# A change to a kernel

A Trainium2 kernel in Tile. Each change is traced through the code before it is run; then its result is given, and at the end why.

## The inputs

From the reference program:

~~~python
kernel_name = 'mk_seq_preln_d1_jaxref_r8_6f34af'
~~~

The reference program's inputs, by name, type and shape:

~~~text
L0_attn_x: float32 [4, 512, 256]
L0_attn_W_in: float32 [256, 256]
L0_attn_b_in: float32 [256]
L0_attn_W_gx: float32 [8, 32, 16]
L0_attn_b_gx: float32 [8, 16]
L0_attn_W_ga: float32 [8, 32, 16]
L0_attn_b_ga: float32 [8, 16]
L0_attn_a_real: float32 [128]
L0_attn_a_imag: float32 [128]
L0_attn_W_out: float32 [256, 256]
L0_attn_b_out: float32 [256]
L0_ffn_gate_w: float32 [32, 256]
L0_ffn_w11: float32 [32, 128, 256]
L0_ffn_w33: float32 [32, 128, 256]
L0_ffn_w22: float32 [32, 256, 128]
L0_ffn_sw1: float32 [256, 256]
L0_ffn_sw2: float32 [256, 256]
L0_ffn_sw3: float32 [256, 256]
~~~

## The kernel

This version passes the check below.

~~~python
import math
from contextlib import ExitStack
import concourse.bass as bass
import concourse.tile as tile
from concourse import mybir
from concourse.masks import make_identity
from concourse._compat import with_exitstack
F32 = mybir.dt.float32
I32 = mybir.dt.int32
AF = mybir.ActivationFunctionType
ALU = mybir.AluOpType
AX = mybir.AxisListType
ET = mybir.EngineType
PSUM = bass.MemoryType.PSUM
DRAM = bass.MemoryType.DRAM
SYNC_DEP = mybir.DependencyInfo(mybir.DependencyClass.Sync, mybir.DependencyReason.DATA)
P = 128
B, T, D = 4, 512, 256
KC = D // P
E, INTER = 32, 128
NSH = 2
G, TOPK_G, TOPK = 8, 4, 6
EPG = E // G
ROUTE_SCALE = 2.5
NT = T // P
EC = 4
CH = 32
NCH = T // CH
LN_EPS = 1e-5
TWO_PI = 2.0 * math.pi
MAGIC = 1.5 * 2.0**23
C_BIN, C_BGX, C_BGA, C_AR, C_AI, C_BOUT, NVEC = 0, 2, 3, 4, 5, 6, 8
BPG = 4
NG = B // BPG
CAP = BPG * T
ROWS = E * CAP
NTILE = (TOPK * CAP - E) // P + E
NTILE += NTILE % 2
W_COL, D_COL, ROW = D, D + E, D + 2 * E
NPART = TOPK + 1
FAR = 1048576.0
@with_exitstack
def kernel_body(ctx, tc, x, w_in, w_gx, w_ga, vecs, w_out, gate, w11, w33, w22, sw1, sw3, sw2, out):
    nc = tc.nc
    V, A, PE, GP, SP = nc.vector, nc.scalar, nc.tensor, nc.gpsimd, nc.sync
    const = ctx.enter_context(tc.tile_pool(name="const", bufs=1))
    wts = ctx.enter_context(tc.tile_pool(name="wts", bufs=1))
    dram = ctx.enter_context(tc.tile_pool(name="dram", bufs=1, space=DRAM))
    stage = ctx.enter_context(ExitStack())
    tmp = stage.enter_context(tc.tile_pool(name="tmp", bufs=1))
    small = stage.enter_context(tc.tile_pool(name="small", bufs=1))
    ps_a = stage.enter_context(tc.tile_pool(name="ps_a", bufs=4, space=PSUM))
    ps_x = stage.enter_context(tc.tile_pool(name="ps_x", bufs=2, space=PSUM))
    ps_s = stage.enter_context(tc.tile_pool(name="ps_s", bufs=2, space=PSUM))
    def load_x(b):
        t = tmp.tile([P, KC, T], F32, tag="x", name=f"x_{b}", bufs=3)
        SP.dma_start(out=t, in_=x[:, b])
        return t
    xs = {0: load_x(0)}
    vec = const.tile([P, NVEC], F32, name="vec")
    SP.dma_start(out=vec, in_=vecs)
    bout = const.tile([1, D], F32, name="bout")
    SP.dma_start(out=bout.rearrange("o (c p) -> o c p", p=P), in_=vecs[:, C_BOUT:].rearrange("(o p) c -> o c p", o=1),
                 allow_slow_non_contiguous=True)
    win_sb = const.tile([P, KC, D], F32, name="win_sb")
    SP.dma_start(out=win_sb, in_=w_in.rearrange("(k p) m -> p k m", p=P))
    nh, hi, hj = w_gx.shape
    hpk = nh // KC
    gws = []
    for name, w in (("wgx_sb", w_gx), ("wga_sb", w_ga)):
        t = const.tile([P, KC, hpk * hj], F32, name=name)
        GP.memset(t, 0.0)
        wv = w.rearrange("(k h) i j -> h i k j", k=KC)
        for h in range(hpk):
            SP.dma_start(out=t[h * hi : (h + 1) * hi, :, h * hj : (h + 1) * hj], in_=wv[h])
        gws.append(t)
    wgx_sb, wga_sb = gws
    xs[1] = load_x(1)
    wout_sb = const.tile([P, KC, D], F32, name="wout_sb")
    SP.dma_start(out=wout_sb, in_=w_out.rearrange("(k p) m -> p k m", p=P))
    gate_sb = const.tile([P, KC, E], F32, name="gate_sb")
    SP.dma_start(out=gate_sb, in_=gate)
    s1 = wts.tile([P, NSH, KC, INTER], F32, name="s1")
    s3 = wts.tile([P, NSH, KC, INTER], F32, name="s3")
    s2 = wts.tile([P, NSH, D], F32, name="s2")
    for t, s in ((s1, sw1), (s3, sw3), (s2, sw2)):
        SP.dma_start(out=t, in_=s)
    ident = const.tile([P, P], F32, name="ident")
    make_identity(nc, ident)
    ones = const.tile([P, P], F32, name="ones")
    V.memset(ones, 1.0)
    def column(name, value):
        t = const.tile([P, 1], F32, name=name)
        V.memset(t, value)
        return t
    eps, magic, halfpi, one = column("eps", LN_EPS), column("magic", MAGIC), column("halfpi", math.pi / 2), column("one", 1.0)
    keep = const.tile([P, T], F32, name="keep")
    V.memset(keep, 1.0)
    V.memset(keep.rearrange("p (c s) -> p c s", s=CH)[:, :, 0:1], 0.0)
    minus = const.tile([P, P], F32, name="minus")
    V.memset(minus, -1.0)
    before = const.tile([P, P], F32, name="before")
    GP.affine_select(out=before, in_=minus, pattern=[[1, P]], compare_op=ALU.is_gt, fill=0.0, base=0, channel_multiplier=-1)
    part = const.tile([P, 1], F32, name="part")
    GP.iota(part, pattern=[[0, 1]], base=0, channel_multiplier=1, allow_small_or_imprecise_dtypes=True)
    enum = const.tile([P, E], F32, name="enum")
    GP.iota(enum, pattern=[[1, E]], base=0, channel_multiplier=0, allow_small_or_imprecise_dtypes=True)
    left = const.tile([1, NT, E], F32, name="left")
    GP.iota(left, pattern=[[0, NT], [-CAP, E]], base=ROWS, channel_multiplier=0, allow_small_or_imprecise_dtypes=True)
    grp = const.tile([P, NT, G + 8 - TOPK_G], F32, name="grp")
    V.memset(grp, -1.0)
    cand = const.tile([P, NT, E + 8 - TOPK], F32, name="cand")
    V.memset(cand, -100.0)
    xg = dram.tile([ROWS, ROW], F32, name="xg")
    zz = dram.tile([NPART * CAP, D], F32, name="zz")
    blank = const.tile([P, ROW], F32, name="blank")
    V.memset(blank, 0.0)
    V.memset(blank[:, D_COL:], FAR)
    fill = SP.dma_start(out=xg.rearrange("(e c) d -> c e d", c=CAP)[:P], in_=blank.unsqueeze(1).to_broadcast([P, E, ROW]))
    puts = []
    sums = []
    def unordered(inst, earlier, key):
        if earlier:
            tc.declare_no_dep(inst.ins, group=key, reason="rows are distinct")
        tc.add_to_no_dep_group(key, inst.ins)
        earlier.append(inst)
    def after(inst, others):
        for o in others:
            tc.add_manual_dep(inst.ins, o.ins.name, SYNC_DEP, reason="rows of a table")
    w13 = wts.tile([P, E, KC, 2, INTER], F32, name="w13")
    w2 = wts.tile([P, E, D], F32, name="w2")
    for c in range(E // EC):
        cut = slice(c * EC, (c + 1) * EC)
        for e in range(c * EC, (c + 1) * EC):
            SP.dma_start(out=w13[:, e, :, 0], in_=w11[:, e])
            SP.dma_start(out=w13[:, e, :, 1], in_=w33[:, e])
        SP.dma_start(out=w2[:, cut], in_=w22[:, cut])
    aim = const.tile([P, 1], F32, name="aim")
    V.tensor_scalar(aim, vec[:, C_AI : C_AI + 1], 1.0 / TWO_PI, None, ALU.mult)
    ar = vec[:, C_AR : C_AR + 1]
    sp_u = const.tile([P, 1], F32, name="sp_u")
    V.scalar_tensor_tensor(sp_u, ar, -1.0, ar, ALU.mult, ALU.max)
    A.activation(sp_u, sp_u, AF.Exp, scale=-1.0)
    sp_s = const.tile([P, 1], F32, name="sp_s")
    V.tensor_scalar(sp_s, sp_u, 2.0, None, ALU.add)
    V.reciprocal(sp_s, sp_s)
    V.tensor_mul(sp_s, sp_s, sp_u)
    sp_q = const.tile([P, 1], F32, name="sp_q")
    V.tensor_mul(sp_q, sp_s, sp_s)
    sp_p = const.tile([P, 1], F32, name="sp_p")
    V.memset(sp_p, 1.0 / 17.0)
    for n in (15, 13, 11, 9, 7, 5, 3, 1):
        V.tensor_scalar(sp_p, sp_p, sp_q, 1.0 / n, ALU.mult, ALU.add)
    V.tensor_mul(sp_p, sp_p, sp_s)
    sp_m = const.tile([P, 1], F32, name="sp_m")
    V.tensor_scalar(sp_m, ar, 0.0, None, ALU.max)
    V.scalar_tensor_tensor(sp_m, sp_p, 2.0, sp_m, ALU.mult, ALU.add)
    hlog = const.tile([P, 1], F32, name="hlog")
    V.tensor_scalar(hlog, sp_m, -4.0, None, ALU.mult)
    glog = const.tile([P, 1], F32, name="glog")
    V.tensor_scalar(glog, sp_m, -8.0, None, ALU.mult)
    wneg_sb = const.tile([P, D], F32, name="wneg_sb")
    V.tensor_scalar(wneg_sb, wout_sb[:, 0], -1.0, None, ALU.mult)
    tokens = const.tile([P, B, NT], F32, name="tokens")
    GP.iota(tokens, pattern=[[T, B], [P - TOPK * CAP, NT]], base=-CAP, channel_multiplier=1,
            allow_small_or_imprecise_dtypes=True)
    def layernorm(dst, src, b, which):
        st = small.tile([P, NT, 6], F32, tag=f"st{which}", name=f"st{which}_{b}")
        mv = small.tile([P, NT, 2], F32, tag=f"mv{which}", name=f"mv{which}_{b}")
        rstd = small.tile([P, NT], F32, tag=f"rstd{which}", name=f"rstd{which}_{b}")
        off = small.tile([P, NT], F32, tag=f"off{which}", name=f"off{which}_{b}")
        for j in range(NT):
            V.bn_stats(st[:, j], src[j])
            V.bn_aggr(mv[:, j], st[:, j])
        A.activation(rstd, mv[:, :, 1], AF.Sqrt, bias=eps)
        V.reciprocal(rstd, rstd)
        V.scalar_tensor_tensor(off, mv[:, :, 0], -1.0, rstd, ALU.mult, ALU.mult)
        for j in range(NT):
            A.activation(dst[j], src[j], AF.Identity, scale=rstd[:, j : j + 1], bias=off[:, j : j + 1])
    def to_features(dst, src, b, which):
        for k in range(KC):
            pt = ps_a.tile([P, T], F32, tag="a", name=f"pt{which}_{b}_{k}")
            for j in range(NT):
                PE.transpose(pt[:, j * P : (j + 1) * P], src[j][:, k * P : (k + 1) * P], ident)
            A.copy(dst[:, k], pt)
    def gates(b):
        xb = xs[b]
        src = []
        for q in range(NT // 2):
            pt = ps_a.tile([P, 2, D], F32, tag="a", name=f"px_{b}_{q}")
            for i in range(2):
                j = 2 * q + i
                for k in range(KC):
                    PE.transpose(pt[:, i, k * P : (k + 1) * P], xb[:, k, j * P : (j + 1) * P], ident)
                src.append(pt[:, i])
        xnt = tmp.tile([P, NT, D], F32, tag="xnt", name=f"xnt_{b}")
        layernorm([xnt[:, j] for j in range(NT)], src, b, 1)
        xn = tmp.tile([P, KC, T], F32, tag="xn", name=f"xn_{b}")
        to_features(xn, [xnt[:, j] for j in range(NT)], b, 1)
        xh = tmp.tile([P, KC + 1, T], F32, tag="xh", name=f"xh_{b}", bufs=2)
        for m in range(KC):
            ph = ps_a.tile([P, T], F32, tag="a", name=f"ph_{b}_{m}")
            for k in range(KC):
                PE.matmul(ph, win_sb[:, k, m * P : (m + 1) * P], xn[:, k], start=(k == 0), stop=(k == KC - 1))
            A.activation(xh[:, 1 + m], ph, AF.Identity, bias=vec[:, C_BIN + m : C_BIN + m + 1])
        gx = tmp.tile([P, T], F32, tag="gx", name=f"gx_{b}", bufs=2)
        ga = tmp.tile([P, T], F32, tag="ga", name=f"ga_{b}", bufs=2)
        for g, w, col in ((ga, wga_sb, C_BGA), (gx, wgx_sb, C_BGX)):
            pg = ps_a.tile([P, T], F32, tag="a", name=f"pg_{b}_{col}")
            half = w.shape[2]
            for k in range(KC):
                PE.matmul(pg[k * half : (k + 1) * half], w[:, k], xh[:, 1 + k], start=True, stop=True)
            A.activation(g, pg, AF.Sigmoid, bias=vec[:, col : col + 1])
        A.activation(xh[:, 0], xh[:, 2], AF.Copy, scale=-1.0)
        return xh, gx, ga
    def core(b, xh, gx, ga):
        def t512(tag):
            return tmp.tile([P, T], F32, tag=tag, name=f"{tag}_{b}")
        def two(v):
            return v.unsqueeze(1).to_broadcast([P, 2, T])
        def sincos(s, c, turns, sign):
            A.activation(c, turns, AF.Abs)
            A.activation(c, c, AF.Sin, scale=-TWO_PI, bias=halfpi)
            A.activation(s, turns, AF.Sin, scale=sign * TWO_PI)
        th, kk, s, c = t512("th"), t512("kk"), t512("s"), t512("c")
        A.activation(th, ga, AF.Copy, scale=aim)
        A.activation(kk, th, AF.Identity, bias=magic)
        V.scalar_tensor_tensor(th, kk, MAGIC, th, ALU.subtract, ALU.subtract)
        ph = t512("ph")
        V.tensor_tensor_scan(ph, keep, th, 0.0, ALU.mult, ALU.add)
        phc = ph.rearrange("p (c s) -> p c s", s=CH)
        ck = small.tile([P, NCH], F32, tag="ck", name=f"ck_{b}")
        cs = small.tile([P, NCH], F32, tag="cs", name=f"cs_{b}")
        co = small.tile([P, NCH + 1], F32, tag="co", name=f"co_{b}")
        V.tensor_copy(cs, phc[:, :, CH - 1])
        V.tensor_scalar(ck, cs, MAGIC, MAGIC, ALU.add, ALU.subtract)
        V.tensor_sub(cs, cs, ck)
        V.memset(co[:, 0:1], 0.0)
        V.tensor_tensor_scan(co[:, 1:], keep[:, 1 : NCH + 1], cs, 0.0, ALU.mult, ALU.add)
        V.tensor_tensor(phc, phc, co[:, :NCH].unsqueeze(2).to_broadcast([P, NCH, CH]), ALU.add)
        A.activation(kk, ph, AF.Identity, bias=magic)
        V.scalar_tensor_tensor(ph, kk, MAGIC, ph, ALU.subtract, ALU.subtract)
        sincos(s, c, th, -1.0)
        sphi, cphi = t512("sphi"), t512("cphi")
        sincos(sphi, cphi, ph, 1.0)
        u, p = kk, th
        A.activation(u, ga, AF.Tanh, scale=hlog)
        A.activation(p, ga, AF.Exp, scale=glog)
        V.scalar_tensor_tensor(u, p, 1.0, u, ALU.add, ALU.mult)
        mag = ga
        A.activation(mag, u, AF.Identity, bias=one)
        V.scalar_tensor_tensor(u, u, 2.0, u, ALU.add, ALU.mult)
        nsq = p
        A.activation(nsq, u, AF.Square)
        r = ph
        V.scalar_tensor_tensor(r, u, 1.0, s, ALU.add, ALU.mult)
        V.scalar_tensor_tensor(s, r, 4.0, s, ALU.mult, ALU.mult)
        V.tensor_mul(r, r, c)
        V.scalar_tensor_tensor(nsq, nsq, 1e-30, s, ALU.max, ALU.add)
        A.activation(nsq, nsq, AF.Sqrt)
        V.scalar_tensor_tensor(s, s, 0.5, u, ALU.mult, ALU.subtract)
        V.tensor_add(s, s, nsq)
        w = tmp.tile([P, 3, T], F32, tag="w", name=f"w_{b}")
        A.activation(w[:, 0], s, AF.Sqrt, scale=0.5)
        A.activation(c, s, AF.Abs_reciprocal_sqrt, scale=0.5)
        V.tensor_mul(r, r, c)
        V.tensor_mul(c, w[:, 0], c)
        V.scalar_tensor_tensor(w[:, 1], c, 2.0, r, ALU.subtract, ALU.mult)
        V.tensor_mul(w[:, :2], w[:, :2], two(gx))
        A.activation(w[:, 2], w[:, 0], AF.Copy, scale=-1.0)
        v = tmp.tile([P, 2, T], F32, tag="v", name=f"v_{b}")
        y = tmp.tile([P, 2, T], F32, tag="y", name=f"y_{b}")
        V.tensor_mul(v, w[:, :2], two(cphi))
        V.tensor_mul(w[:, 1:], w[:, 1:], two(sphi))
        V.tensor_add(v, v, w[:, 1:])
        V.tensor_mul(y, xh[:, 1:], two(v[:, 0]))
        V.tensor_mul(v, xh[:, :2], two(v[:, 1]))
        V.tensor_add(y, y, v)
        g = tmp.tile([P, 2, T], F32, tag="v", name=f"g_{b}")
        for i in range(2):
            V.tensor_tensor_scan(g[:, i], mag, y[:, i], 0.0, ALU.mult, ALU.add)
        hc = tmp.tile([P, 3, T], F32, tag="w", name=f"hc_{b}")[:, :2]
        hs = tmp.tile([P, 2, T], F32, tag="y", name=f"hs_{b}")
        V.tensor_mul(hc, g, two(cphi))
        V.tensor_mul(hs, g, two(sphi))
        return hc, hs
    count = const.tile([P, E], F32, name="count")
    V.memset(count, 0.0)
    def route(b, xn2, row):
        def sm(tag, *shape, dt=F32):
            return small.tile([P, *shape], dt, tag=tag, name=f"{tag}_{b}")
        pl = ps_a.tile([P, NT, E], F32, tag="a", name=f"pl_{b}")
        for t in range(NT):
            for k in range(KC):
                PE.matmul(pl[:, t], xn2[:, k, t * P : (t + 1) * P], gate_sb[:, k], start=(k == 0), stop=(k == KC - 1))
        sc = sm("sc", NT, E)
        A.activation(sc, pl, AF.Sigmoid)
        V.tensor_reduce(grp[:, :, :G], sc.rearrange("p t (g e) -> p t g e", e=EPG), AX.X, ALU.max)
        top = sm("top", NT, 8)
        for t in range(NT):
            V.max(out=top[:, t], in_=grp[:, t])
        V.memset(top[:, :, TOPK_G:], -1.0)
        grep = sm("grep", NT, G + 8 - TOPK_G)
        for t in range(NT):
            V.match_replace(out=grep[:, t], in_to_replace=top[:, t], in_values=grp[:, t], imm_value=2.0)
        gout = sm("gout", NT, G)
        V.tensor_scalar(gout, grep[:, :, :G], 2.0, -4.0, ALU.is_lt, ALU.mult)
        for t in range(NT):
            V.tensor_tensor(cand[:, t, :E].rearrange("p (g e) -> p g e", e=EPG), sc[:, t].rearrange("p (g e) -> p g e", e=EPG),
                            gout[:, t].unsqueeze(2).to_broadcast([P, G, EPG]), ALU.add)
        top2 = sm("top2", NT, 8)
        for t in range(NT):
            V.max(out=top2[:, t], in_=cand[:, t])
        den = sm("den", NT)
        V.tensor_reduce(den, top2[:, :, :TOPK], AX.X, ALU.add)
        V.memset(top2[:, :, TOPK:], -100.0)
        crep = sm("crep", NT, E + 8 - TOPK)
        for t in range(NT):
            V.match_replace(out=crep[:, t], in_to_replace=top2[:, t], in_values=cand[:, t], imm_value=-2.0)
        sel = sm("sel", NT, E)
        V.tensor_scalar(sel, crep[:, :, :E], -2.0, None, ALU.is_equal)
        pr = ps_a.tile([P, NT, E], F32, tag="a", name=f"pr_{b}")
        PE.matmul(pr, ones[:1], left, start=True, stop=False)
        PE.matmul(pr, minus, count.unsqueeze(1).to_broadcast([P, NT, E]), start=False, stop=False)
        for t in range(NT - 1):
            PE.matmul(pr[:, t + 1 :], minus, sel[:, t : t + 1].to_broadcast([P, NT - 1 - t, E]), start=False, stop=False)
        PE.matmul(pr, before, sel, start=False, stop=True)
        v = sm("v", NT, E)
        V.tensor_tensor(v, pr, sel, ALU.mult)
        tv = sm("tv", NT, 8)
        for t in range(NT):
            V.max(out=tv[:, t], in_=v[:, t])
        pos = small.tile([P, NT, 8], I32, tag="pos", name=f"pos_{b}", bufs=2)
        V.tensor_scalar(pos, tv, -1.0, float(ROWS), ALU.mult, ALU.add)
        w = sm("w", NT, E)
        V.reciprocal(den, den)
        V.scalar_tensor_tensor(w, crep[:, :, :E], -2.0, sc, ALU.is_equal, ALU.mult)
        V.tensor_tensor(row[:, :, W_COL:D_COL], w, den.unsqueeze(2).to_broadcast([P, NT, E]), ALU.mult)
        ki = sm("ki", NT, E)
        V.tensor_tensor_scan(ki.rearrange("p t e -> p (t e)"), ones, sel.rearrange("p t e -> p (t e)"), 0.0, ALU.mult, ALU.add)
        V.scalar_tensor_tensor(row[:, :, D_COL:], ki, float(CAP), tokens[:, b].unsqueeze(2).to_broadcast([P, NT, E]),
                               ALU.mult, ALU.add)
        for t in range(NT):
            for k in range(TOPK):
                i = GP.indirect_dma_start(
                    out=xg[:, :], out_offset=bass.IndirectOffsetOnAxis(ap=pos[:, t, k : k + 1], axis=0),
                    in_=row[:, t], in_offset=None, bounds_check=ROWS - 1, oob_is_err=False)
                unordered(i, puts, "puts")
                after(i, [fill])
        more = sm("more", E)
        V.tensor_reduce(more, sel.rearrange("p t e -> p e t"), AX.X, ALU.add)
        V.tensor_tensor(count, count, more, ALU.add)
    def rest(b, hc, hs):
        xb = xs.pop(b)
        x1 = [ps_x.tile([P, 2, D], F32, tag="x1", name=f"x1_{b}_{q}") for q in range(NT // 2)]
        outs = [x1[j // 2][:, j % 2] for j in range(NT)]
        for j in range(NT):
            cut = slice(j * P, (j + 1) * P)
            for k in range(KC):
                PE.matmul(outs[j][:, k * P : (k + 1) * P], xb[:, k, cut], ident, start=(j % 2 == 0 and k == 0), stop=False)
            PE.matmul(outs[j], ones[:1], bout, start=False, stop=False)
        for j in range(NT):
            cut = slice(j * P, (j + 1) * P)
            PE.matmul(outs[j], hc[:, 0, cut], wout_sb[:, 0], start=False, stop=False)
            PE.matmul(outs[j], hc[:, 1, cut], wout_sb[:, 1], start=False, stop=False)
            PE.matmul(outs[j], hs[:, 0, cut], wout_sb[:, 1], start=False, stop=False)
            PE.matmul(outs[j], hs[:, 1, cut], wneg_sb, start=False, stop=(j % 2 == 1))
        row = tmp.tile([P, NT, ROW], F32, tag="row", name=f"row_{b}", bufs=2)
        layernorm([row[:, j, :D] for j in range(NT)], outs, b, 2)
        o = tmp.tile([P, NT, D], F32, tag="xnt", name=f"xs_{b}")
        for q in range(NT // 2):
            A.copy(o[:, 2 * q : 2 * q + 2], x1[q])
        xn2 = tmp.tile([P, KC, T], F32, tag="xn2", name=f"xn2_{b}")
        to_features(xn2, [row[:, j, :D] for j in range(NT)], b, 2)
        route(b, xn2, row)
        a = tmp.tile([P, NSH, T], F32, tag="xn", name=f"sa_{b}")
        for i in range(NSH):
            pg = ps_s.tile([P, T], F32, tag="gu", name=f"sg_{b}_{i}")
            pu = ps_s.tile([P, T], F32, tag="gu", name=f"su_{b}_{i}")
            for dst, w in ((pg, s1), (pu, s3)):
                for k in range(KC):
                    PE.matmul(dst, w[:, i, k], xn2[:, k], start=(k == 0), stop=(k == KC - 1))
            A.activation(a[:, i], pg, AF.Silu)
            V.tensor_tensor(a[:, i], pu, a[:, i], ALU.mult)
        for q in range(NT // 2):
            py = ps_x.tile([P, 2, D], F32, tag="x1", name=f"sy_{b}_{q}")
            PE.matmul(py, ident, o[:, 2 * q : 2 * q + 2], start=True, stop=False)
            for i in range(2):
                j = 2 * q + i
                for k in range(NSH):
                    PE.matmul(py[:, i], a[:, k, j * P : (j + 1) * P], s2[:, k], start=False, stop=(i == 1 and k == NSH - 1))
            A.copy(o[:, 2 * q : 2 * q + 2], py)
        at = TOPK * CAP + b * T
        SP.dma_start(out=zz[at : at + T].rearrange("(j p) d -> p j d", p=P), in_=o)
    def tables():
        def sm(tag, *shape, dt=F32):
            return const.tile([P, *shape], dt, name=tag)
        pc = ps_a.tile([P, E], F32, tag="a", name="pc")
        PE.matmul(pc, ones, count, start=True, stop=True)
        n, nt, cum, base = sm("tn", E), sm("tnt", E), sm("tcum", E), sm("tbase", E)
        V.tensor_copy(n, pc)
        V.tensor_scalar(nt, n, 1.0 / P, (P - 1) / (2.0 * P), ALU.mult, ALU.add)
        V.tensor_scalar(nt, nt, MAGIC, MAGIC, ALU.add, ALU.subtract)
        V.tensor_tensor_scan(cum, ones[:, :E], nt, 0.0, ALU.mult, ALU.add)
        V.tensor_sub(base, cum, nt)
        le, ec = sm("tle", E), sm("tec", 1)
        V.tensor_scalar(le, cum, part, 0.0, ALU.is_le, ALU.add, accum_out=ec)
        V.tensor_scalar(ec, ec, float(E - 1), None, ALU.min)
        oh, jk, bt, nn = sm("toh", E), sm("tjk", E), sm("tbt", 1), sm("tnn", 1)
        V.scalar_tensor_tensor(jk, enum, ec, base, ALU.is_equal, ALU.mult, accum_out=bt)
        V.scalar_tensor_tensor(oh, enum, ec, n, ALU.is_equal, ALU.mult, accum_out=nn)
        off, lim, col = sm("toff", 1), sm("tlim", 1), sm("tcol", 3)
        V.tensor_sub(off, part, bt)
        V.tensor_scalar(off, off, float(P), None, ALU.mult)
        V.tensor_scalar(lim, nn, float(-P), 0.0, ALU.add, ALU.max)
        V.tensor_tensor(lim, lim, off, ALU.min)
        V.tensor_copy(col[:, 0:1], ec)
        V.tensor_scalar(col[:, 1:2], ec, float(CAP), lim, ALU.mult, ALU.add)
        V.tensor_sub(col[:, 2:3], off, lim)
        pt = ps_a.tile([P, P], F32, tag="a", name="ptt")
        PE.transpose(pt[:3], col, ident)
        reg = const.tile([3, P], I32, name="treg")
        V.tensor_copy(reg, pt[:3])
        dg = small.tile([P, 2, P], F32, tag="tdg", name="tdg")
        V.tensor_scalar(dg[:, 0], ident, col[:, 0:1], None, ALU.mult)
        V.tensor_scalar(dg[:, 1], ident, col[:, 2:3], None, ALU.mult)
        pb = ps_a.tile([P, 2, P], F32, tag="a", name="pb")
        PE.matmul(pb, ones, dg, start=True, stop=True)
        et, had = sm("tet", P), sm("thad", P)
        V.tensor_copy(et, pb[:, 0])
        V.tensor_scalar(had, pb[:, 1], part, FAR, ALU.is_gt, ALU.mult)
        return reg, et, had
    made = {0: gates(0), 1: gates(1)}
    for b in range(B):
        h = core(b, *made.pop(b))
        if b + 2 < B:
            xs[b + 2] = load_x(b + 2)
            made[b + 2] = gates(b + 2)
        rest(b, *h)
    reg, et, had = tables()
    stage.close()
    ffn = ctx.enter_context(tc.tile_pool(name="ffn", bufs=2))
    ps_m = ctx.enter_context(tc.tile_pool(name="ps_m", bufs=1, space=PSUM))
    own = ffn.tile([P, B, NT, D], F32, name="own", bufs=1)
    for b in range(B):
        at = TOPK * CAP + b * T
        SP.dma_start(out=own[:, b], in_=zz[at : at + T].rearrange("(j p) d -> p j d", p=P))
    NR = 8
    ORDER = mybir.DependencyInfo(mybir.DependencyClass.NoSync, mybir.DependencyReason.SCHED_ONLY)
    regs, used = {}, {0: [], 1: []}
    def number(t, which, engine, most):
        c, i = divmod(t, NR)
        if (c, which) not in regs:
            loads, regs[c, which] = nc.values_load_multi_w_load_instructions(
                reg[which : which + 1, c * NR : (c + 1) * NR], engines=[engine], min_val=0, max_val=most,
                skip_runtime_bounds_check_because="both are clamped where they are computed")
            for i0 in loads if used[which] else ():
                tc.add_manual_dep(i0.ins, used[which][max(0, len(used[which]) - 3)], ORDER, reason="few registers")
        return regs[c, which][i]
    st = {}
    def read(p):
        rows = ffn.tile([P, 2, ROW], F32, tag="rows", name=f"rows_{p}", bufs=5)
        for i in range(2):
            d = SP.dma_start(out=rows[:, i], in_=xg[bass.ds(number(2 * p + i, 1, ET.SP, ROWS - P), P), :])
            after(d, puts)
            used[1].append(d.ins.name)
        st[p] = [rows]
    def spread(p):
        rows = st[p][0]
        pt = ps_m.tile([P, 2, KC, P], F32, tag="xt", name=f"pxt_{p}")
        for i in range(2):
            for k in range(KC):
                PE.transpose(pt[:, i, k], rows[:, i, k * P : (k + 1) * P], ident)
        xt = ffn.tile([P, 2, KC, P], F32, tag="xt", name=f"xt_{p}")
        A.copy(xt, pt)
        oh = ffn.tile([P, 2, E], F32, tag="oh", name=f"oh_{p}")
        ee = et[:, 2 * p : 2 * p + 2].unsqueeze(2).to_broadcast([P, 2, E])
        V.tensor_tensor(oh, enum.unsqueeze(1).to_broadcast([P, 2, E]), ee, ALU.is_equal)
        pick = ffn.tile([P, 2, 2, E], F32, tag="pick", name=f"pick_{p}")
        V.tensor_tensor(pick, rows[:, :, D:].rearrange("p i (w e) -> p i w e", e=E),
                        oh.unsqueeze(2).to_broadcast([P, 2, 2, E]), ALU.mult)
        cd = ffn.tile([P, 2, 2], F32, tag="cd", name=f"cd_{p}", bufs=4)
        V.tensor_reduce(cd, pick, AX.X, ALU.add)
        place = ffn.tile([P, 2], I32, tag="place", name=f"place_{p}", bufs=12)
        V.tensor_tensor(place, cd[:, :, 1], had[:, 2 * p : 2 * p + 2], ALU.add)
        st[p] = [xt, cd, place]
    def up(p):
        xt, cd, place = st[p]
        gu = ps_m.tile([P, 2, 2, INTER], F32, tag="gu", name=f"gu_{p}", bufs=2)
        for i in range(2):
            e = number(2 * p + i, 0, ET.PE, E - 1)
            for k in range(KC):
                m = PE.matmul(gu[:, i], xt[:, i, k], w13[:, bass.ds(e, 1), k].rearrange("p o w i -> p (o w i)"),
                              start=(k == 0), stop=(k == KC - 1))
            used[0].append(m.ins.name)
        s = ffn.tile([P, 2, INTER], F32, tag="silu", name=f"silu_{p}")
        A.activation(s, gu[:, :, 0], AF.Silu)
        a = ffn.tile([P, 2, INTER], F32, tag="act", name=f"act_{p}")
        for i in range(2):
            V.scalar_tensor_tensor(a[:, i], s[:, i], cd[:, i, 0:1], gu[:, i, 1], ALU.mult, ALU.mult)
        st[p] = [a, place]
    def down(p):
        a, place = st.pop(p)
        pt = ps_m.tile([P, 2, P], F32, tag="at", name=f"pat_{p}")
        for i in range(2):
            PE.transpose(pt[:, i], a[:, i], ident)
        at = ffn.tile([P, 2, P], F32, tag="at", name=f"at_{p}")
        V.tensor_copy(at, pt)
        py = ps_m.tile([P, 2, D], F32, tag="y", name=f"y_{p}", bufs=2)
        for i in range(2):
            e = number(2 * p + i, 0, ET.PE, E - 1)
            PE.matmul(py[:, i], at[:, i], w2[:, bass.ds(e, 1)].rearrange("p o d -> p (o d)"), start=True, stop=True)
        y = ffn.tile([P, 2, D], F32, tag="ysb", name=f"ysb_{p}", bufs=6)
        A.activation(y, py, AF.Copy, scale=ROUTE_SCALE)
        for i in range(2):
            s = GP.indirect_dma_start(
                out=zz[: TOPK * CAP], out_offset=bass.IndirectOffsetOnAxis(ap=place[:, i : i + 1], axis=0),
                in_=y[:, i], in_offset=None, bounds_check=TOPK * CAP - 1, oob_is_err=False)
            unordered(s, sums, "sums")
    n = NTILE // 2
    AHEAD = 4
    for p in range(AHEAD):
        read(p)
    for p in range(n + 2):
        if p + AHEAD < n:
            read(p + AHEAD)
        if p < n:
            spread(p)
        if 0 <= p - 1 < n:
            up(p - 1)
        if 0 <= p - 2 < n:
            down(p - 2)
    zk = zz[: TOPK * CAP].rearrange("(k t) d -> t k d", k=TOPK)
    for b in range(B):
        o = ffn.tile([P, KC, T], F32, tag="o", name=f"o_{b}")
        for j in range(NT):
            at = b * T + j * P
            z = ffn.tile([P, TOPK, D], F32, tag="z", name=f"z_{b}_{j}", bufs=4)
            d = (SP if j % 2 == 0 else A).dma_start(out=z, in_=zk[at : at + P])
            after(d, sums)
            half = TOPK // 2
            V.tensor_tensor(z[:, :half], z[:, :half], z[:, half:], ALU.add)
            for k in range(1, half):
                V.tensor_tensor(z[:, 0], z[:, 0], z[:, k], ALU.add)
            pt = ps_m.tile([P, KC, P], F32, tag="z", name=f"pz_{b}_{j}")
            for k in range(KC):
                cut = slice(k * P, (k + 1) * P)
                PE.matmul(pt[:, k], z[:, 0, cut], ident, start=True, stop=False)
                PE.matmul(pt[:, k], own[:, b, j, cut], ident, start=False, stop=True)
            A.copy(o[:, :, j * P : (j + 1) * P], pt)
        SP.dma_start(out=out[:, b], in_=o)
def kernel(**inputs):
    import numpy as np
    import concourse.bacc as bacc
    from concourse.bass_utils import run_bass_kernel_spmd
    def get(name):
        return np.asarray(inputs[name])
    def attn(name):
        return get("L0_attn_" + name)
    def up(w):
        return w.reshape(-1, INTER, KC, P).transpose(3, 0, 2, 1)
    cols = [attn("b_in").reshape(2, P), attn("b_gx").reshape(1, P), attn("b_ga").reshape(1, P),
            attn("a_real").reshape(1, P), attn("a_imag").reshape(1, P), attn("b_out").reshape(2, P)]
    args = {
        "x": attn("x").reshape(B, T, KC, P).transpose(3, 0, 2, 1),
        "w_in": attn("W_in"),
        "w_gx": attn("W_gx"),
        "w_ga": attn("W_ga"),
        "vecs": np.concatenate(cols, 0).T,
        "w_out": attn("W_out"),
        "gate": get("L0_ffn_gate_w").reshape(E, KC, P).transpose(2, 1, 0),
        "w11": up(get("L0_ffn_w11")),
        "w33": up(get("L0_ffn_w33")),
        "w22": get("L0_ffn_w22").transpose(2, 0, 1),
        "sw1": up(get("L0_ffn_sw1")),
        "sw3": up(get("L0_ffn_sw3")),
        "sw2": get("L0_ffn_sw2").reshape(D, NSH, INTER).transpose(2, 1, 0),
    }
    nc = bacc.Bacc("TRN2", target_bir_lowering=False, num_devices=1)
    arrays, aps = {}, []
    for name, a in args.items():
        a = np.ascontiguousarray(a)
        arrays[f"in_{name}_dram"] = a
        aps.append(nc.dram_tensor(f"in_{name}_dram", a.shape, mybir.dt.from_np(a.dtype), kind="ExternalInput").ap())
    aps.append(nc.dram_tensor("out_dram", (P, B, KC, T), F32, kind="ExternalOutput").ap())
    with tile.TileContext(nc) as tc:
        kernel_body(tc, *aps)
    r = run_bass_kernel_spmd(nc, [arrays], core_ids=[0])
    got = r.results[0]["out_dram"]
    return np.ascontiguousarray(got.transpose(1, 3, 2, 0)).reshape(B, T, D)
~~~

## The check

Each version is built for the chip and then run in the instruction-level simulator with its race detector on. The run must end, and the outputs must be finite and agree with the reference within bounds. A version can fail by a data race, a semaphore race, a deadlock, NaN or inf, wrong values, a read of memory that it has not written, or a refusal by the build. The simulator fills memory that was never written with NaN and refuses most reads of bytes that still belong to an earlier tile. Tile gives a tile its slot at its first write; tiles of one tag take their slots in the order in which the code first writes them, while other ready work may be reordered; a deadlock over slots is found when the kernel is built.

## Change 1, to the kernel above

~~~diff
--- before.py
+++ after.py
@@ -37,7 +37,8 @@
 NTILE = (TOPK * CAP - E) // P + E
 NTILE += NTILE % 2
 W_COL, D_COL, ROW = D, D + E, D + 2 * E
-NPART = TOPK + 1
+NSUM = TOPK // 2
+SPARE = 4 * P
 FAR = 1048576.0
 @with_exitstack
 def kernel_body(ctx, tc, x, w_in, w_gx, w_ga, vecs, w_out, gate, w11, w33, w22, sw1, sw3, sw2, out):
@@ -112,13 +113,17 @@
     cand = const.tile([P, NT, E + 8 - TOPK], F32, name="cand")
     V.memset(cand, -100.0)
     xg = dram.tile([ROWS, ROW], F32, name="xg")
-    zz = dram.tile([NPART * CAP, D], F32, name="zz")
+    zz = dram.tile([NSUM * CAP + SPARE, D], F32, name="zz")
     blank = const.tile([P, ROW], F32, name="blank")
     V.memset(blank, 0.0)
     V.memset(blank[:, D_COL:], FAR)
     fill = SP.dma_start(out=xg.rearrange("(e c) d -> c e d", c=CAP)[:P], in_=blank.unsqueeze(1).to_broadcast([P, E, ROW]))
     puts = []
     sums = []
+    zv = zz[: NSUM * CAP].rearrange("(t k) d -> t k d", k=NSUM)
+    clear = [SP.dma_start(out=v.rearrange("(c p) d -> p c d", p=P),
+                          in_=blank[:, :D].unsqueeze(1).to_broadcast([P, v.shape[0] // P, D]))
+             for v in (*(zv[:, k] for k in range(1, NSUM)), zz[NSUM * CAP :])]
     def unordered(inst, earlier, key):
         if earlier:
             tc.declare_no_dep(inst.ins, group=key, reason="rows are distinct")
@@ -162,7 +167,12 @@
     wneg_sb = const.tile([P, D], F32, name="wneg_sb")
     V.tensor_scalar(wneg_sb, wout_sb[:, 0], -1.0, None, ALU.mult)
     tokens = const.tile([P, B, NT], F32, name="tokens")
-    GP.iota(tokens, pattern=[[T, B], [P - TOPK * CAP, NT]], base=-CAP, channel_multiplier=1,
+    GP.iota(tokens, pattern=[[NSUM * T, B], [NSUM * P - TOPK, NT]], base=-1, channel_multiplier=NSUM,
+            allow_small_or_imprecise_dtypes=True)
+    fourth = const.tile([P, NT], F32, name="fourth")
+    GP.iota(fourth, pattern=[[TOPK, NT]], base=NSUM + 1, channel_multiplier=0, allow_small_or_imprecise_dtypes=True)
+    spare = const.tile([P, NTILE], F32, name="spare")
+    GP.iota(spare, pattern=[[0, NTILE * P // SPARE], [P, SPARE // P]], base=NSUM * CAP, channel_multiplier=1,
             allow_small_or_imprecise_dtypes=True)
     def layernorm(dst, src, b, which):
         st = small.tile([P, NT, 6], F32, tag=f"st{which}", name=f"st{which}_{b}")
@@ -336,10 +346,11 @@
         V.reciprocal(den, den)
         V.scalar_tensor_tensor(w, crep[:, :, :E], -2.0, sc, ALU.is_equal, ALU.mult)
         V.tensor_tensor(row[:, :, W_COL:D_COL], w, den.unsqueeze(2).to_broadcast([P, NT, E]), ALU.mult)
-        ki = sm("ki", NT, E)
+        ki, late = sm("ki", NT, E), sm("v", NT, E)
         V.tensor_tensor_scan(ki.rearrange("p t e -> p (t e)"), ones, sel.rearrange("p t e -> p (t e)"), 0.0, ALU.mult, ALU.add)
-        V.scalar_tensor_tensor(row[:, :, D_COL:], ki, float(CAP), tokens[:, b].unsqueeze(2).to_broadcast([P, NT, E]),
-                               ALU.mult, ALU.add)
+        V.tensor_tensor(late, ki, fourth.unsqueeze(2).to_broadcast([P, NT, E]), ALU.is_ge)
+        V.tensor_tensor(ki, ki, tokens[:, b].unsqueeze(2).to_broadcast([P, NT, E]), ALU.add)
+        V.scalar_tensor_tensor(row[:, :, D_COL:], late, -float(NSUM), ki, ALU.mult, ALU.add)
         for t in range(NT):
             for k in range(TOPK):
                 i = GP.indirect_dma_start(
@@ -390,8 +401,7 @@
                 for k in range(NSH):
                     PE.matmul(py[:, i], a[:, k, j * P : (j + 1) * P], s2[:, k], start=False, stop=(i == 1 and k == NSH - 1))
             A.copy(o[:, 2 * q : 2 * q + 2], py)
-        at = TOPK * CAP + b * T
-        SP.dma_start(out=zz[at : at + T].rearrange("(j p) d -> p j d", p=P), in_=o)
+        clear.append(SP.dma_start(out=zv[b * T : (b + 1) * T, 0].rearrange("(j p) d -> p j d", p=P), in_=o))
     def tables():
         def sm(tag, *shape, dt=F32):
             return const.tile([P, *shape], dt, name=tag)
@@ -428,7 +438,7 @@
         PE.matmul(pb, ones, dg, start=True, stop=True)
         et, had = sm("tet", P), sm("thad", P)
         V.tensor_copy(et, pb[:, 0])
-        V.tensor_scalar(had, pb[:, 1], part, FAR, ALU.is_gt, ALU.mult)
+        V.scalar_tensor_tensor(had, pb[:, 1], part, spare, ALU.is_gt, ALU.mult)
         return reg, et, had
     made = {0: gates(0), 1: gates(1)}
     for b in range(B):
@@ -441,10 +451,6 @@
     stage.close()
     ffn = ctx.enter_context(tc.tile_pool(name="ffn", bufs=2))
     ps_m = ctx.enter_context(tc.tile_pool(name="ps_m", bufs=1, space=PSUM))
-    own = ffn.tile([P, B, NT, D], F32, name="own", bufs=1)
-    for b in range(B):
-        at = TOPK * CAP + b * T
-        SP.dma_start(out=own[:, b], in_=zz[at : at + T].rearrange("(j p) d -> p j d", p=P))
     NR = 8
     ORDER = mybir.DependencyInfo(mybir.DependencyClass.NoSync, mybir.DependencyReason.SCHED_ONLY)
     regs, used = {}, {0: [], 1: []}
@@ -482,7 +488,9 @@
         cd = ffn.tile([P, 2, 2], F32, tag="cd", name=f"cd_{p}", bufs=4)
         V.tensor_reduce(cd, pick, AX.X, ALU.add)
         place = ffn.tile([P, 2], I32, tag="place", name=f"place_{p}", bufs=12)
-        V.tensor_tensor(place, cd[:, :, 1], had[:, 2 * p : 2 * p + 2], ALU.add)
+        to = ffn.tile([P, 2], F32, tag="to", name=f"to_{p}")
+        V.tensor_tensor(to, cd[:, :, 1], spare[:, 2 * p : 2 * p + 2], ALU.min)
+        V.tensor_tensor(place, to, had[:, 2 * p : 2 * p + 2], ALU.max)
         st[p] = [xt, cd, place]
     def up(p):
         xt, cd, place = st[p]
@@ -514,9 +522,15 @@
         A.activation(y, py, AF.Copy, scale=ROUTE_SCALE)
         for i in range(2):
             s = GP.indirect_dma_start(
-                out=zz[: TOPK * CAP], out_offset=bass.IndirectOffsetOnAxis(ap=place[:, i : i + 1], axis=0),
-                in_=y[:, i], in_offset=None, bounds_check=TOPK * CAP - 1, oob_is_err=False)
-            unordered(s, sums, "sums")
+                out=zz[:, :], out_offset=bass.IndirectOffsetOnAxis(ap=place[:, i : i + 1], axis=0),
+                in_=y[:, i], in_offset=None, bounds_check=NSUM * CAP + SPARE - 1, compute_op=ALU.add)
+            t = len(sums)
+            if t < NSUM:
+                after(s, clear)
+            tc.declare_no_dep(s.ins, group=f"sum{t}", reason="these have no token's sum in common")
+            for i0 in range(1, NSUM):
+                tc.add_to_no_dep_group(f"sum{t + i0}", s.ins)
+            sums.append(s)
     n = NTILE // 2
     AHEAD = 4
     for p in range(AHEAD):
@@ -530,23 +544,17 @@
             up(p - 1)
         if 0 <= p - 2 < n:
             down(p - 2)
-    zk = zz[: TOPK * CAP].rearrange("(k t) d -> t k d", k=TOPK)
     for b in range(B):
         o = ffn.tile([P, KC, T], F32, tag="o", name=f"o_{b}")
         for j in range(NT):
             at = b * T + j * P
-            z = ffn.tile([P, TOPK, D], F32, tag="z", name=f"z_{b}_{j}", bufs=4)
-            d = (SP if j % 2 == 0 else A).dma_start(out=z, in_=zk[at : at + P])
+            z = ffn.tile([P, NSUM, D], F32, tag="z", name=f"z_{b}_{j}", bufs=8)
+            d = (SP if j % 2 == 0 else A).dma_start(out=z, in_=zv[at : at + P])
             after(d, sums)
-            half = TOPK // 2
-            V.tensor_tensor(z[:, :half], z[:, :half], z[:, half:], ALU.add)
-            for k in range(1, half):
-                V.tensor_tensor(z[:, 0], z[:, 0], z[:, k], ALU.add)
             pt = ps_m.tile([P, KC, P], F32, tag="z", name=f"pz_{b}_{j}")
             for k in range(KC):
-                cut = slice(k * P, (k + 1) * P)
-                PE.matmul(pt[:, k], z[:, 0, cut], ident, start=True, stop=False)
-                PE.matmul(pt[:, k], own[:, b, j, cut], ident, start=False, stop=True)
+                for i in range(NSUM):
+                    PE.matmul(pt[:, k], z[:, i, k * P : (k + 1) * P], ident, start=(i == 0), stop=(i == NSUM - 1))
             A.copy(o[:, :, j * P : (j + 1) * P], pt)
         SP.dma_start(out=out[:, b], in_=o)
 def kernel(**inputs):
~~~

### Trace

1. Hunks in order.
- Constants: `NSUM` = 3, `SPARE` = 512; `NPART` goes.
- `zz` becomes [6144 + 512, 256]; `zv` views the first 6144 rows as [token, 3, D]; `clear` zeroes slots 1, 2 and the spare rows from `blank[:, :D]`.
- `tokens` gets a new pattern; new const tiles `fourth` [P, 4] and `spare` [P, NTILE].
- `route`: `late` takes tag "v" in `small` (bufs=1); the destination column is recomputed.
- `rest`: `o` goes to `zv[..., 0]`, and the DMA joins `clear`.
- `tables`: `had` is now a `scalar_tensor_tensor` with `spare`.
- `own` and its four loads go.
- `spread`: new tile `to`; `place` = max(min(dest, spare), had).
- `down`: the scatter accumulates with `compute_op=ALU.add`, loses `oob_is_err=False`, and gets new no-dep groups.
- Final loop: `z` is [P, 3, D], bufs=8, summed by three matmuls per `pt[:, k]`.

2. Constants. CAP = 4·512 = 2048, ROWS = 65536. NTILE = (6·2048 − 32)//128 + 32 = 12256//128 + 32 = 95 + 32 = 127. It is odd, so `NTILE += NTILE % 2` gives 128 = P, n = 64.

3. Does `spare` fit its pattern and `had`? Pattern [[0, 128·128//512 = 32], [128, 4]] gives 128 elements, value 6144 + 128·(t mod 4) + p, range 6144..6655, inside `bounds_check` 6655. `had` [P, 128], `pb[:, 1]` [P, 128] and `spare` [P, 128] agree. The op reads one PSUM tensor, one SBUF tensor and the pointer `part`, all from partition 0. The GpSimd iota writes `spare` before either read.

4. Destination arithmetic. Each token selects 6 experts, so at the r-th pick in tile t, `ki` = 6t + r. `tokens[p, b, t]` = −1 + 1536b + 378t + 3p. The sum is 3·(512b + 128t + p) + r − 1. `fourth[t]` = 4 + 6t, so `late` = 1 for r ≥ 4 and 3 is subtracted. Picks 1..6 go to slots 0, 1, 2, 0, 1, 2. First token, r = 1: row 0. Last token, r = 6: 3·2047 + 2 = 6143. `zv` "(t k)" reads row 3·token + k, which matches.

5. Tag "v": can `late` wait for ever? `v` is last read by `V.max(out=tv[:, t], in_=v[:, t])`, which needs nothing of `late`. `late` is first written afterwards and read once, before the next batch's `v`. One slot serves both.

6. Initial contents of `zz`. Slots 1, 2 and the 512 spare rows are zeroed (`v.shape[0] // P` = 16, 16, 4); slot 0 is written by the four `rest` DMAs. Every row is written. Scatters 0, 1, 2 carry `after(s, clear)`. Scatter t ≥ 3 is exempted only from members of `sum{t}`, so its dependency on `zz` stays. Each `clear` DMA sends 2048 rows of 1 KiB at most, far below any descriptor limit.

7. Uniqueness within one scatter. The Trainium skill, "DMA: Bandwidth & Descriptors", states that repeated indices in one scatter keep one writer. Real rows of one tile belong to one expert and to distinct tokens. Blank rows (FAR) give min(FAR, spare) = spare; repeated rows (`col[:, 2] > p`) give max(dest, spare) = spare, since dest ≤ 6143. Spare rows differ per partition. No index repeats. Rows read from `xg` are those read before, selected by `lim`, and finite.

8. Which scatters are unordered? Scatter s joins `sum{s+1}` and `sum{s+2}`; scatter t declares no dependency on `sum{t}` = {t−1, t−2}. Scatter 0: empty group. Scatter 5: free of 4 and 3, ordered after 2. Scatter 127: free of 126, 125. Spare rows: t, t−1, t−2 differ mod 4, so disjoint; t−4 shares the rows but is ordered.

9. Can two scatters within distance 2 hit the same real row? A row 3·token + k receives picks r and r+3, so experts e1 < e2 with two picked experts between them. Those two have count ≥ 1, so each owns at least one tile: `nt` = round(n/128 + 127/256) gives 1 for n = 1 (0.504), 1 for n = 128 (1.496), 2 for n = 129 (1.504). Tiles run in expert order through `cum`. So any tile of e2 lies at least 3 after any tile of e1, and the dependency holds. The same page says an accumulating DMA beside another access of the same bytes loses writes; distance ≥ 3 keeps them ordered.

10. Can a token be sent twice by one expert? In an expert's last tile `lim` = n − 128 < `off`, and the first `off − lim` rows are marked by `had` and go to spare. Trailing tiles past `cum[31]` clamp `ec` to 31. For these `off` = 128·(p − base) ≥ 128·nt, `lim` = max(n − 128, 0). With n ≥ 128, `off − lim` ≥ 128, so every row is marked. With 0 < n < 128, `lim` = 0 and `off` ≥ 128: all marked. With n = 0 the first has `off` = 0 and all rows are blank. All reach spare, in bounds, so dropping `oob_is_err=False` meets no out-of-range index.

11. Values in spare rows. Blank rows have zero data and zero weight; repeated rows add finite values. Spare is never read by `zv`.

12. Ties. If a token had other than 6 selections, step 4 would shift. `match_replace` replaces six top values plus two −100 pads; `sel` tests == −2.0, and candidates lie in (0,1) or (−4,−3), so six are selected.

13. Removed `own` loads. They ordered only `own` against the `rest` stores. The new `z` load reads `zv`, carries `after(d, sums)`, and the scatters come after `clear`. Sum: slot 0 = residual + shared + picks 1, 4; slots 1, 2 hold the other four. `pt[:, k]` groups run one after another in one bank; the second `start=True` clears bits, not data, of a finished group, as the Trainium skill's "PSUM — Partial Sum Buffer" describes.

14. Space. `own` frees 16 KiB; `z` goes from 4·6 KiB to 8·3 KiB, the same 24 KiB; const grows by 528 bytes, padding aside. `late` reuses a slot. The first stage's total sees only that small growth. PSUM tags are unchanged.

15. Legality. The accumulate is issued from GpSimd with fp32 on both sides. `place` is an I32 output of a `tensor_tensor` max on fp32 values below 2^24, exact. `to` (bufs=2) is written and read within one `spread`. `clear` DMAs touch interleaved but disjoint rows of `zz`; no exemption is declared among them.

16. Weighing. No fault certain on any schedule was found. The riskiest new access is the accumulating scatter into `zz` with two neighbours unordered; it is closed by `for i0 in range(1, NSUM)`, which limits the exemption to distance 2, together with step 9's distance of 3 and the four rotating spare blocks. A race report there remains the likeliest failure, a build refusal the next. The forecast is a pass.

Verdict before the run: it passes the check (chance of passing: 77 in 100).

### Result

The version failed with a data race.

~~~text
RaceCondition: Single-core race (core 0)
READ(zz_143) without proper synchronization with prior op WRITE(zz_143) that updates DMASW2_49 to 208, but this READ only waited on DMASW2_49 >= 192. Both are SDMA packets (numbered per (queue, engine) ring, over the whole run, in the order their producers registered them): prior is packet #98 on SWDGE queue 0 (qPoolDynamic) engine 0; current is packet #102 on SWDGE queue 0 (qPoolDynamic) engine 0: same ring (engine 0), but no packet from #98 up to (not including) #102 carries DMB, and a bit on the later packet itself orders nothing before it. Remedy: DMB on the earlier packet (or one between  [cut]
Prior Instruction I-2004 :  PL DMACopy wait:S[Activation_49]>=183 out=[dt.float32@zz_143_set:[[256, 6656], [1, 256]]] in=[dt.float32@ysb_1_2000_set:[[512, 128], [1, 256]], dt.int32@place_1_1885_set:[[2, 128], [1, 1]], R[Pool_val_6655_2002]] queue=qPoolDynamic mode=Copy oob_is_err=True cce_op=AluOpType.add single_packet=False ant_dge_precooked=False  update:S[DMASW2_49]+=16
Current Instruction I-2130 :  PL DMACopy wait:S[Activation_49]>=189 out=[dt.float32@zz_143_set:[[256, 6656], [1, 256]]] in=[dt.float32@ysb_3_2126_set:[[512, 128], [1, 256]], dt.int32@place_3_1978_set:[[2, 128], [1, 1]], R[Pool_val_6655_2128]] queue=qPoolDynamic mode=Copy oob_is_err=True cce_op=AluOpType.add single_packet=False ant_dge_precooked=False  update:S[DMASW6_49]+=16
~~~

## Trying a fix

The message (cut after its DMB remedy) sets two accumulating scatters of `zz` against each other: earlier I-2004, from `ysb_1`, and later I-2130, from `ysb_3`. The earlier completion brings DMASW2_49 to 208; the later read is covered only to 192. They lie on one ring, where a read is not ordered after an earlier write. Pairs 1 and 3 issue scatters 2, 3 and 6, 7, so the distance is at least 3; packets #98 and #102 make 2 and 6 likely, which share a spare block. Steps 6 and 8 trusted inferred dependencies, but `declare_no_dep` evidently leaves gaps: likely, an exempt latest writer hides older ones. The repair tried orders every pair at distance `NSUM` or more explicitly. `down` is the only place that makes these writes; earlier `puts` have distinct rows.

~~~diff
--- before.py
+++ after.py
@@ -526,6 +526,5 @@
                 in_=y[:, i], in_offset=None, bounds_check=NSUM * CAP + SPARE - 1, compute_op=ALU.add)
             t = len(sums)
-            if t < NSUM:
-                after(s, clear)
+            after(s, clear + sums[: max(0, t - NSUM + 1)])
             tc.declare_no_dep(s.ins, group=f"sum{t}", reason="these have no token's sum in common")
             for i0 in range(1, NSUM):
~~~

Scatter t now waits explicitly for scatters 0 to t−3 and for all seven initializing DMAs, whatever Tile infers or reorders. Scatter 6 thus waits for 2. Distances 1 and 2 stay free, with disjoint rows by steps 8 and 9. The patch adds 7875 edges between scatters, fewer than the 12288 from row reads to `puts`, and no memory; edges point backwards, so no cycle arises. The remaining risk is a hidden report for a free pair, or wrong values. Chance of passing: 82 in 100.

The patched version passed the check.

The run confirms that explicit waits end the reported race; the patched version was not run on a chip. It does not show why Tile kept no wait, for which the try gave only a likely reason, or which rows clashed. The patch cures the fault. Pairs at distance 1 and 2 stay free, so it takes back none of the overlap that the change wanted; from t = 3 on, naming `clear` again should be redundant.

## Why change 1 failed

The rule comes from the Trainium skill, "DMA: Bandwidth & Descriptors": an accumulate reads its destination and writes it later, so it must wait for the semaphore of an earlier DMA on the same bytes. Before the change each real row was written once by a plain copy, and blank rows were dropped out of bounds.

On a chip (not run), a clash in spare rows would not reach the output: the accumulates themselves read those rows, but no load through `zv` does. The same missing order can cover token rows shared at distance 3 or more, though not at every such distance, and there additions could be lost.

The trace in hindsight. Step 8 went wrong: "t−4 shares the rows but is ordered"; its "Scatter 5: free of 4 and 3, ordered after 2" rests on the same ground. It found the shared spare rows, then assumed that Tile keeps a dependency on every older writer of `zz` once the two newest are exempted. No printed line gives that wait: under `if t < NSUM:`, `after(s, clear)` covers scatters 0 to 2 alone, and names no scatter.

The printed code warned of this. Where the kernel exempts DMAs with `unordered`, it states remaining orders by hand: `after(i, [fill])`, `after(d, puts)`, `after(d, sums)`. The new scatters had no such line among themselves; the patched version gives them one.

The same assumption undoes step 6 ("so its dependency on `zz` stays") and step 9 ("the dependency holds"); step 9's distance of 3 is itself right. Step 16 closed the risk on `for i0 in range(1, NSUM)`, a line that removes dependencies and adds none. Step 10 says that `lim` = n − 128 < `off` in an expert's last tile, which is too strong: when n is a multiple of 128 the two are equal, and when n < 128 both are 0. No row is then marked, and none needs to be, so its conclusion stands.

To carry over. When an accumulating DMA is exempted with `declare_no_dep` from some accesses of its tensor, list every other access that shares bytes with it, dump rows included, and find what makes the later one wait for the earlier one's completion, directly or through another wait. An exemption limited to near neighbours does not show that older writers are waited on.
